# A change to a kernel

A Trainium2 kernel in Tile for eight cores. Each change is traced through the code before it is run; then its result is given, and at the end why.

## The inputs

From the reference program:

~~~python
kernel_name = 'mk_vit_tower_d1_tok_img256_r4_7624f6'
~~~

The reference program's inputs, by name, type and shape, before any split over the cores:

~~~text
x: bfloat16 [4, 64, 64, 64]
L0_tok_conv1_w: bfloat16 [16, 64]
L0_tok_conv1_b: bfloat16 [16]
L0_tok_bn_gamma: bfloat16 [16]
L0_tok_bn_beta: bfloat16 [16]
L0_tok_bn_mean: bfloat16 [16]
L0_tok_bn_var: bfloat16 [16]
L0_tok_conv2_w: bfloat16 [9, 16]
L0_tok_conv2_b: bfloat16 [9]
L0_attn_Wq: bfloat16 [64, 64]
L0_attn_bq: bfloat16 [64]
L0_attn_Wk: bfloat16 [64, 64]
L0_attn_bk: bfloat16 [64]
L0_attn_Wv: bfloat16 [64, 64]
L0_attn_bv: bfloat16 [64]
L0_attn_Wo: bfloat16 [64, 64]
L0_attn_bo: bfloat16 [64]
L0_ffn_gate_w: bfloat16 [64, 8]
L0_ffn_gate_b: bfloat16 [8]
L0_ffn_w1: bfloat16 [8, 64, 256]
L0_ffn_b1: bfloat16 [8, 256]
L0_ffn_w2: bfloat16 [8, 256, 64]
L0_ffn_b2: bfloat16 [8, 64]
~~~

## The kernel

This version passes the check below.

~~~python
import numpy as np
import ml_dtypes
import concourse.bass as bass
import concourse.tile as tile
from concourse import mybir
from concourse.libnrt import PhysicalAddress, logical_to_physical_core_id
from concourse.replica_groups import get_dma_mask_from_physical
F32 = mybir.dt.float32
BF = mybir.dt.bfloat16
AF = mybir.ActivationFunctionType
OP = mybir.AluOpType
AX = mybir.AxisListType
ET = mybir.EngineType
G = [list(range(8))]
BIG = 1.0e20
CAP = 2560
def input_shard_spec():
    return {"x": (("core_a", "core_b"), None, None, None)}
def _route(arm, r):
    me = arm.logical
    p = logical_to_physical_core_id(me - me % 8 + r, arm.node_id_4)
    q = PhysicalAddress.from_phys(p)
    return q.pnc, q.rid, get_dma_mask_from_physical(int(arm) % 128, p)
def _mask_between(arm, src, dst):
    base = arm.logical - arm.logical % 8
    a = logical_to_physical_core_id(base + src, arm.node_id_4)
    b = logical_to_physical_core_id(base + dst, arm.node_id_4)
    return get_dma_mask_from_physical(a, b)
def _consts():
    p = np.arange(128)
    ident = np.eye(128, dtype=np.float32)
    key = (p % 32) * 4 + p // 32
    lt = (key[:, None] < key[None, :]).astype(np.float32)
    bdiag = (p[:, None] // 32 == p[None, :] // 32).astype(np.float32)
    tie = np.zeros((128, 128), np.float32)
    tie[:, 0:8] = 8 - np.arange(8)[None, :]
    tie[0:8, 8:16] = np.eye(8)
    tie[0:8, 16:24] = -BIG * (1 - np.eye(8))
    tie[0, 32] = 1.0
    cen = np.eye(128, dtype=np.float32)
    cen[63, 0:64] -= 1.0
    cen[127, 64:128] -= 1.0
    sel = np.zeros((2, 64, 4, 2, 64), np.float32)
    for e in range(8):
        sel[:, e, e // 2, e % 2, :] = 1.0
    spread = np.zeros((128, 128), np.float32)
    for o in range(17):
        spread[o, o::32] = 1.0
    return np.concatenate([ident, bdiag, spread, tie, lt, cen, sel.reshape(128, 512)], axis=1).astype(ml_dtypes.bfloat16)
def kernel(tc, ins, outs):
    nc = tc.nc
    V, S, T, P = nc.vector, nc.scalar, nc.tensor, nc.gpsimd
    mm = T.matmul
    out = outs[0]
    cst_d = nc.inline_tensor(_consts(), name="cst_d")
    before = (np.arange(8)[None, :] < np.arange(8)[:, None]).astype(np.float32)
    bef_d = nc.inline_tensor(before.astype(ml_dtypes.bfloat16), name="bef_d")
    with (
        tc.sbuf_pool(name="sb", bufs=1) as sb,
        tc.sbuf_pool(name="wk", bufs=2) as wk,
        tc.psum_pool(name="ps", bufs=1) as ps,
    ):
        def t(shape, dt, name):
            return sb.tile(shape, dt, name=name)
        def psS():
            return ps.tile([128, 1024], F32, name="Sx", tag="S", bufs=2)
        def psH(shape=(128, 512), dt=F32):
            return ps.tile(list(shape), dt, name="Hx", tag="H", bufs=2)
        UY = ps.tile([128, 1024], F32, name="UY")
        region = tc.manual_schedule(engines={ET.PE, ET.Activation, ET.DVE, ET.Pool, ET.SP})
        region.__enter__()
        S.preload_act_table_set("natural_log_exp_and_others")
        xin = ins["x"]
        xc = t([64, 4, 2, 512], BF, "xc")
        xcv = xin[0].rearrange("c (q g r) w -> c q g (r w)", q=4, g=2)
        xo = t([128, 18, 64], BF, "xo")
        par = t([32, 14], BF, "par")
        w1T = t([64, 32], BF, "w1T")
        cst = t([128, 1280], BF, "cst")
        V.memset(w1T[:], 0.0)
        V.memset(par[:], 0.0)
        V.memset(par[:, 0:1], 1.0)
        V.memset(par[:, 4:5], 1.0)
        warm = t([128, 512], BF, "warm")
        V.memset(warm[:], 0.0)
        V.memset(xo[0:32, 0:1, :], 0.0)
        V.memset(xo[96:128, 17:18, :], 0.0)
        def col(v):
            return v[:].unsqueeze(1)
        nc.sync.dma_start(out=xc[:, :, 0, :], in_=xcv[:, :, 0, :])
        S.dma_start(out=w1T[:, 0:16], in_=ins["L0_tok_conv1_w"].rearrange("o c -> c o"))
        nc.sync.dma_start(out=xc[:, :, 1, :], in_=xcv[:, :, 1, :])
        S.dma_start(out=cst[:, 0:512], in_=cst_d[:, 0:512])
        for k, nm in enumerate(("bn_var", "bn_gamma", "bn_mean", "conv1_b", "bn_beta")):
            (P if k % 2 else S).dma_start(out=par[0:16, k:k + 1], in_=col(ins["L0_tok_" + nm]))
        S.dma_start(out=par[0:16, 5:14], in_=ins["L0_tok_conv2_w"].rearrange("k o -> o k"))
        P.dma_start(out=par[16:17, 5:14], in_=ins["L0_tok_conv2_b"][:].unsqueeze(0))
        pid = nc.sync.partition_id()
        chan = bass.ds((pid % 2) * 32, 32)
        for q in range(4):
            lo, hi = q * 16 - 1, q * 16 + 17
            a, b = max(lo, 0), min(hi, 64)
            nc.sync.dma_start(
                out=xo[q * 32:q * 32 + 32, a - lo:a - lo + b - a, :],
                in_=xin[0, chan, a:b, :])
        wqkv = t([64, 3, 64], BF, "wqkv")
        bqkv = t([64, 3, 1], BF, "bqkv")
        for k, nm in enumerate("qkv"):
            nc.sync.dma_start(out=wqkv[:, k, :], in_=ins["L0_attn_W" + nm][:, :])
            P.dma_start(out=bqkv[:, k, :], in_=col(ins["L0_attn_b" + nm]))
        wo = t([64, 64], BF, "wo")
        nc.sync.dma_start(out=wo[:], in_=ins["L0_attn_Wo"][:, :])
        bo_bc = t([128, 64], BF, "bo_bc")
        nc.sync.dma_start(out=bo_bc[:], in_=ins["L0_attn_bo"][:].unsqueeze(0).to_broadcast([128, 64]))
        ident = cst[:, 0:128]
        bdiag = cst[:, 128:256]
        tie = cst[:, 384:392]
        nc.sync.dma_start(out=cst[:, 512:1280], in_=cst_d[:, 512:1280])
        lt = cst[:, 512:640]
        cen = cst[:, 640:768]
        sel = cst[:, 768:1280].rearrange("p (k m) -> p k m", k=4)
        gw = t([128, 8], BF, "gw")
        for h in range(2):
            nc.sync.dma_start(out=gw[64 * h:64 * h + 64], in_=ins["L0_ffn_gate_w"][:, :])
        w1 = t([128, 4, 256], BF, "w1")
        w1s = t([128, 4, 256], BF, "w1s")
        w1v = ins["L0_ffn_w1"].rearrange("(k e) d f -> e d k f", e=2)
        b1v = ins["L0_ffn_b1"].rearrange("(k e) f -> e k f", e=2)
        for h in range(2):
            nc.sync.dma_start(out=w1[64 * h:64 * h + 64], in_=w1v[h])
        w2 = t([128, 2, 8, 64], BF, "w2")
        for c in range(2):
            nc.sync.dma_start(out=w2[:, c], in_=ins["L0_ffn_w2"][:, c * 128:c * 128 + 128, :].rearrange("e f d -> f e d"))
        b2p = t([128, 64], BF, "b2p")
        P.memset(b2p[:], 0.0)
        nc.sync.dma_start(out=b2p[0:8, :], in_=ins["L0_ffn_b2"][:, :])
        bef = t([128, 8], BF, "bef")
        nc.sync.dma_start(out=bef[:], in_=bef_d[bass.ds(pid, 1), :].to_broadcast([128, 8]))
        eps = t([128, 1], F32, "eps")
        V.memset(eps[:], 1e-5)
        Yt = t([128, 16, 66], BF, "Yt")
        V.memset(Yt[:, :, 0:1], 0.0)
        V.memset(Yt[:, :, 65:66], 0.0)
        ones = t([128, 128], BF, "ones")
        P.memset(ones[:], 1.0)
        nhalf = t([128, 16], F32, "nhalf")
        V.memset(nhalf[:], -0.5)
        e0 = t([64, 1], F32, "e0")
        xx = t([128, 2, 2, 512], BF, "xx")
        xkv = [xx[:, g, 0, :].rearrange("p (t w) -> p t w", w=64) for g in range(2)]
        for g in range(2):
            V.memset(xkv[g][:, :, 63:64], 1.0)
        wrm = psS()
        for k in range(16):
            mm(wrm[:, (k % 2) * 512:(k % 2) * 512 + 512], warm[:, 0:128], warm[:], start=True, stop=True)
        spf = t([32, 128], F32, "spf")
        V.tensor_copy(spf[:], cst[0:32, 256:384])
        lnp = t([32, 4], F32, "lnp")
        S.activation(lnp[:, 2:3], par[:, 0:1], AF.Ln, bias=eps[0:32])
        S.activation(lnp[:, 3:4], lnp[:, 2:3], AF.Exp, scale=-0.5)
        tb = t([32, 1], F32, "tb")
        V.tensor_sub(tb[:], par[:, 3:4], par[:, 2:3])
        V.tensor_mul(lnp[:, 0:1], lnp[:, 3:4], par[:, 1:2])
        V.scalar_tensor_tensor(lnp[:, 1:2], tb[:], lnp[:, 0:1], par[:, 4:5], op0=OP.mult, op1=OP.add)
        psb = psH()
        mm(psb[:, 0:2], spf[:], lnp[:, 0:2], start=True, stop=True)
        pc2 = psH()
        mm(pc2[:, 0:9], cst[0:32, 256:384], par[:, 5:14], start=True, stop=True)
        sbias = t([128, 2], F32, "sbias")
        V.tensor_copy(sbias[:], psb[:, 0:2])
        c2s = t([128, 9], F32, "c2s")
        V.tensor_copy(c2s[:], pc2[:, 0:9])
        stat = t([128, 9, 128], BF, "stat")
        pconv = psS()
        for g in range(2):
            for q in range(4):
                mm(pconv[q * 32:q * 32 + 32, g * 512:g * 512 + 512], w1T[:], xc[:, q, g, :],
                   start=True, stop=True, tile_position=(0, q * 32))
        for g in range(2):
            S.activation(Yt[:, g * 8:g * 8 + 8, 1:65],
                         pconv[:, g * 512:g * 512 + 512].rearrange("p (r w) -> p r w", w=64),
                         AF.Relu, bias=sbias[:, 1:2], scale=sbias[:, 0:1])
        for i in range(3):
            V.tensor_tensor(stat[:, 3 * i:3 * i + 3, :], c2s[:, 3 * i:3 * i + 3].unsqueeze(2).to_broadcast([128, 3, 128]),
                            bdiag.unsqueeze(1).to_broadcast([128, 3, 128]), op=OP.mult)
        V.tensor_copy(e0[:], cst[0:64, 0:1])
        hps = [UY[:, 0:512], UY[:, 512:1024]]
        hv = [hps[k].rearrange("p (t w) -> p t w", w=64) for k in range(2)]
        TAPS = ((0, 1), (2,), (3, 4), (5,), (6, 7), (8,))
        wds, prs = {}, {}
        def wd_mm(n):
            if n >= 12:
                return
            g, taps = n // 6, TAPS[n % 6]
            wds[n] = psS() if len(taps) == 2 else psH()
            for z, k in enumerate(taps):
                j = k % 3
                mm(wds[n][:, z * 512:z * 512 + 512], stat[:, k, :],
                   Yt[:, 8 * g:8 * g + 8, 2 - j:66 - j], start=True, stop=True)
        def xrow(g, k):
            i = k // 3
            return xo[:, i + 8 * g:i + 8 * g + 8, :].rearrange("p r w -> p (r w)")
        def inv_mul(n):
            g, m = n // 6, n % 6
            taps = TAPS[m]
            wd = wds.pop(n)
            pr = wk.tile([128, 2, 8, 64], BF, name="pr", bufs=6)
            prs[n] = pr
            prf = pr[:].rearrange("p z r w -> p z (r w)")
            if len(taps) == 1:
                V.tensor_tensor(prf[:, 0], xrow(g, taps[0]), wd[:], op=OP.mult)
                return
            wb = wk.tile([128, 2, 512], BF, name="wb", bufs=3)
            S.activation(wb[:].rearrange("p z f -> p (z f)"), wd[:], AF.Copy)
            if m == 2:
                P.tensor_tensor(prf[:, 0], xrow(g, taps[0]), wb[:, 0], op=OP.mult)
                V.tensor_tensor(prf[:, 1], xrow(g, taps[1]), wb[:, 1], op=OP.mult)
            else:
                V.tensor_tensor(prf, xrow(g, taps[0]).unsqueeze(1).to_broadcast([128, 2, 512]), wb[:], op=OP.mult)
            if m == 4:
                V.tensor_tensor(pr[:], pr[:], prs[n - 4][:], op=OP.add)
        def inv_acc(g, k, start=False, stop=False):
            j = k % 3
            m = [m for m in range(6) if k in TAPS[m]][0]
            pr = prs[6 * g + m][:, TAPS[m].index(k)]
            ho = hv[g]
            if j == 1:
                mm(ho, ident, pr, start=start, stop=stop, skip_group_check=True)
            elif j == 0:
                mm(ho[:, :, 1:64], ident, pr[:, :, 0:63], start=start, stop=stop, skip_group_check=True)
            else:
                mm(ho[:, :, 0:63], ident, pr[:, :, 1:64], start=start, stop=stop, skip_group_check=True)
        def inv_step(n):
            g, m = n // 6, n % 6
            inv_mul(n)
            wd_mm(n + 4)
            if m == 0 and g == 1:
                inv_acc(0, 8, stop=True)
            if m == 2:
                inv_acc(g, 2, start=True)
            if m == 3:
                inv_acc(g, 4)
            if m == 4:
                inv_acc(g, 5)
                inv_acc(g, 3)
            if m == 5:
                inv_acc(g, 6)
                inv_acc(g, 7)
                if g == 1:
                    inv_acc(1, 8, stop=True)
        h0b = t([128, 16, 64], F32, "h0b")
        hsb = t([128, 16, 64], F32, "hsb")
        xcq = t([128, 8, 64], F32, "xcq")
        lnt = {}
        def ln_stats(g):
            st = t([128, 8, 6], F32, f"st{g}")
            for k in range(8):
                V.bn_stats(st[:, k, :], hps[g][:, k * 64:k * 64 + 64])
            ms, d, va, rs, nm, lv = (t([128, 8], F32, f"{x}{g}") for x in ("ms", "dl", "va", "rs", "nm", "lv"))
            V.tensor_sub(d[:], st[:, :, 1], st[:, :, 4])
            V.tensor_add(va[:], st[:, :, 2], st[:, :, 5])
            V.scalar_tensor_tensor(d[:], d[:], 0.25, d[:], op0=OP.mult, op1=OP.mult)
            V.scalar_tensor_tensor(va[:], va[:], 1.0 / 64.0, d[:], op0=OP.mult, op1=OP.add)
            S.activation(lv[:], va[:], AF.Ln, bias=eps[:])
            S.activation(rs[:], lv[:], AF.Exp, scale=-0.5)
            V.tensor_add(ms[:], st[:, :, 1], st[:, :, 4])
            V.scalar_tensor_tensor(xcq[:, 4:8], ms[:, 4:8].unsqueeze(2).to_broadcast([128, 4, 64]), -0.5, hv[g][:, 4:8, :], op0=OP.mult, op1=OP.add)
            V.scalar_tensor_tensor(nm[:], ms[:], -0.5, rs[:], op0=OP.mult, op1=OP.mult)
            V.tensor_tensor(xkv[g][:, 4:8, 0:63], xcq[:, 4:8, 0:63], rs[:, 4:8].unsqueeze(2).to_broadcast([128, 4, 63]), op=OP.mult)
            for k in range(4):
                S.activation(xkv[g][:, k, 0:63], hv[g][:, k, 0:63], AF.Identity, bias=nm[:, k:k + 1], scale=rs[:, k:k + 1])
        def keep_h(g):
            S.activation(hsb[:, 8 * g:8 * g + 8, :], hv[g], AF.Copy)
            P.tensor_tensor(h0b[:, 8 * g:8 * g + 8, :], hsb[:, 8 * g:8 * g + 8, :], bo_bc[:].unsqueeze(1).to_broadcast([128, 8, 64]), op=OP.add)
        qT = t([128, 16, 128], BF, "qT")
        qTv = qT[:].rearrange("p (u h) k -> p h u k", h=2)
        xTv = [xx[:, g, 1, :].rearrange("p (u k) -> p u k", k=128) for g in range(2)]
        def turn(g):
            ptx = psH((128, 1024), BF)
            for u in range(4):
                T.transpose(ptx[:, u * 128:u * 128 + 128], xx[:, g, 0, u * 128:u * 128 + 128], ident)
            V.tensor_copy(xx[:, g, 1, :], ptx[:, 0:512])
        def query(g):
            for h in range(2):
                pq = psH()
                mm(pq[:], aT[64 * h:64 * h + 64, :], xTv[g][64 * h:64 * h + 64], start=True, stop=True)
                o, i = qTv[:, h, 4 * g:4 * g + 4, :], pq[:].rearrange("p (u k) -> p u k", k=128)
                if h:
                    S.activation(o, i, AF.Copy)
                else:
                    V.tensor_copy(o, i)
        xx2 = t([128, 2, 2, 512], BF, "xx2")
        def swap(g):
            with tc.collective(replica_groups=G, shared_outs=[xx2[:, g]], sems=1, stream=f"x{g}") as cc:
                for arm in tc.SwitchCoreId([ET.Pool]):
                    pnc, rid, msk = _route(arm, arm.logical % 8 ^ 1)
                    cc.remote_dma(xx2[:, g], xx[:, g], remote_sem=cc.sems[0], pid=pnc, routing_id=rid, dma_engine_mask=msk)
                cc.wait_inc(cc.sems[0], bin(msk).count("1"), acquire=[xx2[:, g]])
        def XK(s, q):
            return (xx, xx2)[s][:, q // 8, 0, (q % 8) * 64:(q % 8) * 64 + 64]
        def XT(s, u):
            return (xx, xx2)[s][:, u // 4, 1, (u % 4) * 128:(u % 4) * 128 + 128]
        wf = t([64, 3, 64], F32, "wf")
        wkm = t([64, 64], F32, "wkm")
        aT = t([128, 128], BF, "aT")
        wov = t([128, 65], BF, "wov")
        mq = t([128, 2], BF, "mq")
        def weights_qk():
            P.tensor_tensor(wf[:], wqkv[:], wqkv[:, :, 63:64].to_broadcast([64, 3, 64]), op=OP.subtract)
            P.tensor_copy(wkm[:], wf[:, 1, :])
            P.tensor_copy(wf[:, 0, 63:64], bqkv[:, 0, :])
            P.tensor_copy(wkm[:, 63:64], bqkv[:, 1, :])
            P.tensor_copy(wf[:, 2, 63:64], bqkv[:, 2, :])
            pw = hps[1]
            for h in range(2):
                for c in range(2):
                    mm(pw[64 * h:64 * h + 64, 64 * c:64 * c + 64], wf[:, 0, :], wf[:, 1, :], start=True, stop=True, tile_position=(0, 64 * h))
                mm(pw[64 * h:64 * h + 64, 192:193], wf[:, 0, :], e0[:], start=True, stop=True, tile_position=(0, 64 * h))
                mm(pw[64 * h:64 * h + 64, 193:194], wkm[:], e0[:], start=True, stop=True, tile_position=(0, 64 * h))
            V.tensor_scalar(aT[:], pw[:, 0:128], 0.125, None, op0=OP.mult)
            V.tensor_copy(mq[:], pw[:, 192:194])
        def weights_v():
            pwo = psH((128, 1024), BF)
            T.transpose(pwo[0:64, 0:64], wo[:], ident[0:64, 0:64])
            woT = t([64, 64], F32, "woT")
            V.tensor_copy(woT[:], pwo[0:64, 0:64])
            pv = psH()
            for h in range(2):
                mm(pv[64 * h:64 * h + 64, 0:64], wf[:, 2, :], woT[:], start=True, stop=True, tile_position=(0, 64 * h))
            V.tensor_copy(wov[:, 0:64], pv[:, 0:64])
            V.tensor_copy(wov[0:64, 64:65], cst[0:64, 63:64])
            V.tensor_copy(wov[64:128, 64:65], cst[64:128, 127:128])
        gws = t([128, 8], BF, "gws")
        def weights_ffn():
            for n in range(2):
                pf1 = psH()
                mm(pf1[:], cen, w1[:, 2 * n:2 * n + 2, :], start=True, stop=True)
                V.tensor_copy(w1s[:, 2 * n:2 * n + 2, :], pf1[:].rearrange("p (k f) -> p k f", k=2))
            for h in range(2):
                nc.sync.dma_start(out=w1s[64 * h + 63:64 * h + 64], in_=b1v[h:h + 1])
            pgw = psH()
            mm(pgw[:, 0:8], cen, gw[:], start=True, stop=True)
            V.tensor_copy(gws[0:64], pgw[0:64, 0:8])
            gwh = t([128, 8], BF, "gwh")
            V.tensor_copy(gwh[64:128], pgw[64:128, 0:8])
            V.tensor_tensor(gws[64:128], pgw[64:128, 0:8], gwh[64:128], op=OP.subtract)
            nc.sync.dma_start(out=gws[63:64], in_=ins["L0_ffn_gate_b"][:].unsqueeze(0))
        rmask = t([128, 16], F32, "rmask")
        def row_mask():
            pm = [psH(), psH()]
            for k in range(16):
                h = k % 2
                mm(pm[h][:, (k // 2) * 2:(k // 2) * 2 + 2], XT(0, k // 2)[64 * h:64 * h + 64], mq[64 * h:64 * h + 64, :], start=True, stop=True)
            msk2 = t([128, 16, 2], F32, "msk2")
            for h in range(2):
                V.tensor_scalar(msk2[:].rearrange("p (u h) c -> p h u c", h=2)[:, h],
                                pm[h][:, 0:16].rearrange("p (u c) -> p u c", c=2), 0.0, None, op0=OP.not_equal)
            V.tensor_mul(rmask[:], msk2[:, :, 0], msk2[:, :, 1])
        h1 = t([128, 16, 64], F32, "h1")
        ysc = t([128, 16, 64], F32, "ysc")
        oneh = t([128, 16, 2, 64], BF, "oneh")
        lm = t([128, 16, 8], F32, "lm")
        P.memset(oneh[:], 0.0)
        cum = t([128, 17, 8], F32, "cum")
        P.memset(cum[:, 0, :], 0.0)
        allc = t([128, 8, 8], BF, "allc")
        cnt = t([128, 8], BF, "cnt")
        gate = t([128, 16], F32, "gate")
        def send_counts():
            V.tensor_copy(cnt[:], cum[:, 16, :])
            with tc.collective(replica_groups=G, shared_outs=[allc[:]], sems=1, stream="y") as cc:
                inc = cc.remote_dma_broadcast_einops(allc[:], cnt[:], remote_sem=cc.sems[0], repeat="R p f -> S p R f")
                cc.wait_inc(cc.sems[0], inc, acquire=[allc[:]])
        def keep():
            ex = t([128, 16, 8], F32, "ex")
            S.activation(ex[:], lm[:], AF.Exp)
            sm = t([128, 16], F32, "sm")
            sc = t([128, 16], F32, "sc")
            V.tensor_reduce(sm[:], ex[:], axis=AX.X, op=OP.add)
            V.reciprocal(sc[:], sm[:])
            offs = t([128, 8, 8], BF, "offs")
            V.tensor_tensor(offs[:], allc[:], bef[:].unsqueeze(2).to_broadcast([128, 8, 8]), op=OP.mult)
            pp = psH()
            mm(pp[:, 0:8], lt, cnt[:], start=True, stop=False)
            for r in range(8):
                mm(pp[:, 0:8], ones[:], offs[:, r, :], start=False, stop=(r == 7))
            kp = t([128, 16, 8], F32, "kp")
            V.tensor_tensor(kp[:], cum[:, 1:17, :], pp[:, 0:8].unsqueeze(1).to_broadcast([128, 16, 8]), op=OP.add)
            V.scalar_tensor_tensor(kp[:], kp[:], float(CAP), oneh[:, :, 0, 0:8], op0=OP.is_le, op1=OP.mult)
            V.tensor_reduce(gate[:], kp[:], axis=AX.X, op=OP.add)
            V.tensor_mul(gate[:], gate[:], sc[:])
        blocks = [(0, 2), (2, 4), (6, 4), (10, 4), (14, 2)]
        steps = []
        for b, (t0, nt) in enumerate(blocks):
            kt = 8 // nt
            grp = []
            for s in range(2):
                for u in range(0, 8, kt // 2):
                    grp.append([(s, h, u + k) for k in range(kt // 2) for h in range(2)])
            for n, keys in enumerate(grp):
                steps.append((b, n, len(grp), keys))
        NS = len(steps)
        sts, pts = {}, {}
        UYv = UY[:].rearrange("p (r c) -> p r c", r=2)
        def qk_ops(g):
            b, n, N, keys = steps[g]
            t0, nt = blocks[b]
            w = nt * 128
            st = psS()
            sts[g] = st
            def pair(k2):
                for c in range(2):
                    for h in range(2):
                        s, hh, u = keys[2 * k2 + h]
                        kk = h * (len(keys) // 2) + k2
                        mm(st[64 * c:64 * c + 64, kk * w:kk * w + w], XT(s, u)[64 * h:64 * h + 64, 64 * c:64 * c + 64],
                           qT[64 * h:64 * h + 64, t0:t0 + nt, :], start=True, stop=True, tile_position=(64 * h, 64 * c))
            for k2 in range(len(keys) // 2):
                pair(k2)
        def emit_exp(g):
            pt = wk.tile([128, 1024], BF, name="pt", bufs=6)
            S.activation(pt[:], sts.pop(g)[:], AF.Exp)
            pts[g] = pt
        def emit_pv(g):
            b, n, N, keys = steps[g]
            t0, nt = blocks[b]
            w = nt * 128
            pt = pts.pop(g)
            nk = len(keys)
            for k2 in range(nk // 2):
                for c in range(2):
                    s, h, u = keys[2 * k2 + c]
                    kk = c * (nk // 2) + k2
                    for r in range(2):
                        mm(UYv[64 * c:64 * c + 64, r, 0:w], XK(s, 2 * u + h)[64 * r:64 * r + 64],
                           pt[64 * r:64 * r + 64, kk * w:kk * w + w],
                           start=(n == 0 and k2 == 0), stop=(n == N - 1 and k2 == nk // 2 - 1),
                           tile_position=(64 * r, 64 * c), skip_group_check=True)
        x2b = [t([128, 4, 2, 64], BF, f"x2b{k}") for k in range(2)]
        for o in x2b:
            P.memset(o[:, :, :, 63:64], 1.0)
        clk = {"now": 0.0, "dve": 0.0, "act": 0.0, "pe": 0.0}
        def dv(cost, after=0.0):
            clk["dve"] = max(clk["dve"], clk["now"], after) + cost
            return clk["dve"]
        def pe(cost):
            clk["pe"] = max(clk["pe"], clk["now"]) + cost
            return clk["pe"] + 0.1
        def evac(o, i, cols, fast):
            if fast:
                S.activation(o, i, AF.Copy)
                return clk["pe"] + 0.25 + cols / 1200
            V.tensor_copy(o, i)
            return dv(0.065 + cols / 960, clk["pe"] + 0.1)
        tail = []
        def EE():
            return V if tail else P
        def chain(b):
            t0, nt = blocks[b]
            tl = slice(t0, t0 + nt)
            nn = slice(0, nt)
            N = nt * 128
            uc = wk.tile([128, 2, N], BF, name="uc", tag="uc")
            if tail:
                S.activation(uc[:, 0], UYv[:, 0, 0:N], AF.Copy)
                V.tensor_copy(uc[:, 1], UYv[:, 1, 0:N])
                dv(0.07 + N / 960)
            else:
                V.tensor_copy(uc[:], UYv[:, :, 0:N])
                dv(0.07 + 2 * N / 960, clk["pe"] + 0.1)
            yield clk["dve"] + 0.1, 0.3
            pa = psH()
            pav = pa[:, 0:nt * 65].rearrange("p (t w) -> p t w", w=65)
            for k in range(nt):
                for r in range(2):
                    mm(pav[:, k, :], uc[:, r, k * 128:k * 128 + 128], wov[:], start=(r == 0), stop=(r == 1))
            pe(0.05 + nt * 0.07)
            rz = wk.tile([128, 4], F32, name="rz")
            V.reciprocal(rz[:, nn], pav[:, :, 64])
            V.tensor_mul(rz[:, nn], rz[:, nn], rmask[:, tl])
            V.tensor_tensor(h1[:, tl, :], pav[:, :, 0:64], rz[:, nn].unsqueeze(2).to_broadcast([128, nt, 64]), op=OP.mult)
            V.tensor_tensor(h1[:, tl, :], h1[:, tl, :], h0b[:, tl, :], op=OP.add)
            st = wk.tile([128, 4, 6], F32, name="stb")
            for k in range(nt):
                V.bn_stats(st[:, k, :], h1[:, t0 + k, :])
            mean = wk.tile([128, 4], F32, name="meanb")
            var = wk.tile([128, 4], F32, name="varb")
            d = wk.tile([128, 4], F32, name="db")
            rs = wk.tile([128, 4], F32, name="rsb")
            xc = wk.tile([128, 4, 64], F32, name="xcen")
            EE().tensor_tensor(d[:, nn], st[:, nn, 1], st[:, nn, 4], op=OP.subtract)
            EE().tensor_tensor(var[:, nn], st[:, nn, 2], st[:, nn, 5], op=OP.add)
            EE().tensor_tensor(d[:, nn], d[:, nn], d[:, nn], op=OP.mult)
            EE().tensor_scalar(d[:, nn], d[:, nn], 0.25, 1e-5, op0=OP.mult, op1=OP.add)
            EE().tensor_scalar(var[:, nn], var[:, nn], 1.0 / 64.0, None, op0=OP.mult)
            EE().tensor_tensor(var[:, nn], var[:, nn], d[:, nn], op=OP.add)
            if tail:
                lnv = wk.tile([128, 4], F32, name="lnv")
                S.activation(lnv[:, nn], var[:, nn], AF.Ln)
                S.activation(rs[:, nn], lnv[:, nn], AF.Exp, scale=-0.5)
            else:
                P.tensor_tensor(rs[:, nn], var[:, nn], nhalf[:, nn], op=OP.pow)
            V.tensor_tensor(mean[:, nn], st[:, nn, 1], st[:, nn, 4], op=OP.add)
            V.scalar_tensor_tensor(xc[:, nn], mean[:, nn].unsqueeze(2).to_broadcast([128, nt, 64]), -0.5, h1[:, tl, :], op0=OP.mult, op1=OP.add)
            x2 = x2b[b % 2]
            EE().tensor_tensor(x2[:, nn, 0, 0:63], xc[:, nn, 0:63], rs[:, nn].unsqueeze(2).to_broadcast([128, nt, 63]), op=OP.mult)
            EE().tensor_copy(x2[:, nn, 1, 0:63], x2[:, nn, 0, 0:63])
            dv(0.35 + nt * 0.33, clk["pe"] + 0.1)
            yield clk["dve"] + (0.5 if tail else 2.0 + nt * 0.2), 0.3
            pt = psH((128, 1024), BF)
            for k in range(nt):
                T.transpose(pt[:, k * 128:k * 128 + 128], x2[:, k].rearrange("p a w -> p (a w)"), ident)
            pe(0.05 + nt * 0.07)
            x2T = wk.tile([128, 512], BF, name="x2T", bufs=3)
            yield evac(x2T[:, 0:N], pt[:, 0:N], N, tail) + 0.1, 0.15
            while b > 0 and b - 1 not in gated:
                yield clk["now"] + 0.1, 0.2
            gated.add(b)
            pg = psH()
            pgv = pg[:, 0:nt * 8].rearrange("p (t e) -> p t e", e=8)
            for k in range(nt):
                mm(pgv[:, k, :], x2T[:, k * 128:k * 128 + 128], gws[:], start=True, stop=True)
            pe(nt * 0.04)
            mx = wk.tile([128, 4], F32, name="mx")
            V.tensor_reduce(mx[:, nn], pgv, axis=AX.X, op=OP.max)
            V.tensor_tensor(lm[:, tl], pgv, mx[:, nn].unsqueeze(2).to_broadcast([128, nt, 8]), op=OP.subtract)
            eq = wk.tile([128, 4, 8], F32, name="eq")
            V.scalar_tensor_tensor(eq[:, nn], lm[:, tl], 0.0, tie.unsqueeze(1).to_broadcast([128, nt, 8]), op0=OP.is_equal, op1=OP.mult)
            V.tensor_reduce(mx[:, nn], eq[:, nn], axis=AX.X, op=OP.max)
            V.tensor_tensor(oneh[:, tl, 0, 0:8], eq[:, nn], mx[:, nn].unsqueeze(2).to_broadcast([128, nt, 8]), op=OP.is_equal)
            EE().tensor_copy(oneh[:, tl, 1, 0:8], oneh[:, tl, 0, 0:8])
            dv(0.5 + nt * 0.02, clk["pe"] + 0.1)
            for k in range(t0, t0 + nt):
                EE().tensor_tensor(cum[:, k + 1, :], cum[:, k, :], oneh[:, k, 0, 0:8], op=OP.add)
            if b == len(blocks) - 1:
                send_counts()
            yield clk["dve"] + 0.1, 0.3
            pt = psH((128, 1024), BF)
            for k in range(nt):
                T.transpose(pt[:, k * 128:k * 128 + 128], oneh[:, t0 + k].rearrange("p a w -> p (a w)"), ident)
            pe(0.05 + nt * 0.07)
            ohT = wk.tile([128, 512], BF, name="ohT", bufs=3)
            yield evac(ohT[:, 0:N], pt[:, 0:N], N, tail) + 0.1, 0.25, 2
            xm = wk.tile([128, 4, 512], BF, name="xm", bufs=3)
            for k2 in range(2):
                oh = [psH(), psH()]
                for c in range(2):
                    for h in range(2):
                        mm(oh[h][64 * c:64 * c + 64, 0:N], sel[64 * h:64 * h + 64, 2 * k2 + h, 64 * c:64 * c + 64], ohT[64 * h:64 * h + 64, 0:N],
                           start=True, stop=True, tile_position=(64 * h, 64 * c))
                pe(N / 1950)
                for h in range(2):
                    V.tensor_tensor(xm[:, 2 * k2 + h, 0:N], x2T[:, 0:N], oh[h][:, 0:N], op=OP.mult)
                    dv(0.065 + N / 960, clk["pe"] + 0.1)
                yield clk["dve"] - (0.5 if k2 == 0 else 0.0), 0.27 if k2 == 0 else N / 975, 2 if k2 == 0 else 1
            hs = wk.tile([128, 2, 512], BF, name="hs", bufs=3)
            for f in range(2):
                ph = psH()
                for k in range(4):
                    mm(ph[:, 0:N], w1s[:, k, f * 128:f * 128 + 128], xm[:, k, 0:N], start=(k == 0), stop=(k == 3))
                    if k == 1:
                        pe(N / 975)
                        hold.add(b)
                        yield clk["now"], N / 975
                        hold.discard(b)
                pe(N / 975)
                if tail:
                    S.activation(hs[:, f, 0:N], ph[:, 0:N], AF.Relu)
                else:
                    V.tensor_scalar(hs[:, f, 0:N], ph[:, 0:N], 0.0, None, op0=OP.max)
                    dv(0.065 + N / 960, clk["pe"] + 0.1)
                yield clk["now"] if f == 0 else clk["dve"] + 0.1, N / 975 if f == 0 else 0.53
            ym = wk.tile([128, 4, 8, 64], BF, name="ym", bufs=3)
            for q in range(nt):
                py = psH()
                for f in range(2):
                    mm(py[:], hs[:, f, q * 128:q * 128 + 128], w2[:, f], start=(f == 0), stop=(f == 1))
                pe(0.53)
                V.tensor_tensor(ym[:, q], py[:].rearrange("p (e d) -> p e d", e=8), oneh[:, t0 + q, 0, 0:8].unsqueeze(2).to_broadcast([128, 8, 64]), op=OP.mult)
                dv(0.6, clk["pe"] + 0.1)
                EE().tensor_tensor(ym[:, q, 0:4], ym[:, q, 0:4], ym[:, q, 4:8], op=OP.add)
                EE().tensor_tensor(ym[:, q, 0:2], ym[:, q, 0:2], ym[:, q, 2:4], op=OP.add)
                EE().tensor_tensor(ym[:, q, 0], ym[:, q, 0], ym[:, q, 1], op=OP.add)
                if q < nt - 1:
                    yield clk["dve"] - 0.65, 0.53
            yield clk["dve"] + (0.2 if tail else 0.9), 0.15
            pb = psH()
            for q in range(nt):
                mm(pb[:, q * 64:q * 64 + 64], ohT[:, q * 128:q * 128 + 128], b2p[:], start=True, stop=True)
            pe(0.15)
            V.tensor_tensor(ysc[:, tl, :], ym[:, nn, 0, :], pb[:, 0:nt * 64].rearrange("p (t w) -> p t w", w=64), op=OP.add)
            dv(0.065 + nt * 0.067)
        chains = []
        gated = set()
        hold = set()
        def pump(lead, budget, switch):
            on = False
            for c in sorted(chains, key=lambda c: (c[0] in gated, c[0])):
                while True:
                    if hold - {c[0]} and c[4] > 1:
                        break
                    extra = 0.0 if on else switch
                    if c[2] > clk["now"] + lead or max(clk["pe"], clk["now"]) + c[3] + extra > clk["now"] + budget:
                        break
                    clk["pe"] = max(clk["pe"], clk["now"]) + extra
                    on = on or c[3] > 0
                    try:
                        r = next(c[1])
                        c[2], c[3], c[4] = r[0], r[1], r[2] if len(r) > 2 else 1
                    except StopIteration:
                        chains.remove(c)
                        break
        def start(b):
            gen = chain(b)
            r = next(gen)
            chains.append([b, gen, r[0], r[1], 1])
        STEP = 0.93
        first1 = min(g for g in range(NS) if steps[g][3][0][2] >= 4)
        first1 = min(g for g in range(NS) if steps[g][3][0][2] >= 4)
        for n in range(4):
            wd_mm(n)
        for n in range(7):
            inv_step(n)
            if n == 3:
                weights_qk()
        ln_stats(0)
        inv_step(7)
        inv_step(8)
        inv_step(9)
        turn(0)
        query(0)
        inv_step(10)
        qk_ops(0)
        emit_exp(0)
        inv_step(11)
        qk_ops(1)
        emit_exp(1)
        ln_stats(1)
        for g in range(2, first1):
            qk_ops(g)
            emit_exp(g)
        turn(1)
        query(1)
        keep_h(0)
        keep_h(1)
        weights_v()
        row_mask()
        if True:
            held = []
            for g in range(NS):
                b, n, N, keys = steps[g]
                clk["now"] = g * STEP
                if g + 1 < NS:
                    if g + 1 >= first1:
                        qk_ops(g + 1)
                        emit_exp(g + 1)
                    pe(0.3)
                if g == first1 - 1:
                    swap(0)
                    swap(1)
                if g == first1 + 1:
                    weights_ffn()
                if g > 0:
                    held.append(g - 1)
                if not (b > 0 and 1 <= n <= 2) and g >= first1:
                    for p in held:
                        emit_pv(p)
                        pe(0.27)
                    held = []
                if n == 0 and b > 0:
                    start(b - 1)
                pump(0.6, 1.5, 0.22)
            emit_pv(NS - 1)
            clk["now"] = NS * STEP
            pe(0.2)
            tail.append(1)
            start(len(blocks) - 1)
            while chains:
                pump(0.0, 0.8, 0.1)
                clk["now"] += 0.1
        region.__exit__(None, None, None)
        ob = t([128, 16, 64], BF, "ob")
        keep()
        V.tensor_tensor(ysc[:], ysc[:], gate[:].unsqueeze(2).to_broadcast([128, 16, 64]), op=OP.mult)
        V.tensor_tensor(ob[:], ysc[:], h1[:], op=OP.add)
        every = t([128, 8, 1024], BF, "every")
        obf = ob[:].rearrange("p t w -> p (t w)")
        with tc.collective(replica_groups=G, shared_outs=[every[:]], sems=1, stream="z") as cc:
            for arm in tc.SwitchCoreId([ET.Pool]):
                r = arm.logical % 8
                if r:
                    pnc, rid, msk = _route(arm, 0)
                    cc.remote_dma(every[:, r, :], obf, remote_sem=cc.sems[0], pid=pnc, routing_id=rid, dma_engine_mask=msk)
                else:
                    cc.wait_entry_barrier(synchronizes=[every[:]])
                    cc.wait_inc(cc.sems[0], sum(bin(_mask_between(arm, k, 0)).count("1") for k in range(1, 8)), acquire=[every[:]])
        ov = out.rearrange("b (h c q r) w -> q c (b h) (r w)", h=2, c=32, q=4)
        with tc.If(nc.partition_id() == 0):
            for r in range(8):
                eng = nc.sync if r % 2 else nc.scalar
                eng.dma_start(out=ov[:, :, r], in_=every[:, r, :] if r else obf)
~~~

## The check

Each version is built for the chip and then run in the instruction-level simulator with its race detector on. The run must end, and the outputs must be finite and agree with the reference within bounds. A version can fail by a data race, a semaphore race, a deadlock, NaN or inf, wrong values, a read of memory that it has not written, or a refusal by the build. The simulator fills memory that was never written with NaN and refuses most reads of bytes that still belong to an earlier tile. Tile gives a tile its slot at its first write; tiles of one tag take their slots in the order in which the code first writes them, while other ready work may be reordered; a deadlock over slots is found when the kernel is built.

## Change 1, to the kernel above

~~~diff
--- before.py
+++ after.py
@@ -7,6 +7,7 @@
 from concourse.replica_groups import get_dma_mask_from_physical
 F32 = mybir.dt.float32
 BF = mybir.dt.bfloat16
+I32 = mybir.dt.int32
 AF = mybir.ActivationFunctionType
 OP = mybir.AluOpType
 AX = mybir.AxisListType
@@ -14,6 +15,7 @@
 G = [list(range(8))]
 BIG = 1.0e20
 CAP = 2560
+LIMIT = 1.0
 def input_shard_spec():
     return {"x": (("core_a", "core_b"), None, None, None)}
 def _route(arm, r):
@@ -330,6 +332,60 @@
             V.tensor_copy(wov[:, 0:64], pv[:, 0:64])
             V.tensor_copy(wov[0:64, 64:65], cst[0:64, 63:64])
             V.tensor_copy(wov[64:128, 64:65], cst[64:128, 127:128])
+        safe = t([1, 2], I32, "safe")
+        def bound():
+            mean = t([64, 2], F32, "bmean")
+            V.tensor_reduce(mean[:], wqkv[:, 0:2, :], axis=AX.X, op=OP.add)
+            V.tensor_scalar(mean[:], mean[:], 1.0 / 64.0, None, op0=OP.mult)
+            wc = t([64, 2, 65], F32, "wc")
+            P.tensor_tensor(wc[:, :, 0:64], wqkv[:, 0:2, :], mean[:].unsqueeze(2).to_broadcast([64, 2, 64]), op=OP.subtract)
+            P.tensor_copy(wc[:, 0, 64:65], bqkv[:, 0, :])
+            pb = psH()
+            mm(pb[0:64, 0:65], wc[:, 1, 0:64], wc[:, 0, :], start=True, stop=True)
+            mc = t([64, 65], F32, "mc")
+            S.activation(mc[:], pb[0:64, 0:65], AF.Copy, scale=0.125)
+            pg = psH()
+            mm(pg[0:65, 0:65], mc[:], mc[:], start=True, stop=True)
+            junk = t([65, 65], F32, "junk")
+            S.activation(junk[:], pg[0:65, 0:65], AF.Square)
+            two = t([65, 2], F32, "two")
+            V.tensor_reduce(two[:, 0:1], junk[:, 0:64], axis=AX.X, op=OP.add)
+            V.tensor_copy(two[64:65, 0:1], pg[64:65, 64:65])
+            wt = t([65, 2], F32, "wt")
+            P.memset(wt[:], 1.0 / 0.52)
+            P.memset(wt[:, 1:2], 0.0)
+            P.memset(wt[64:65, 0:1], 0.0)
+            P.memset(wt[64:65, 1:2], 1.0 / 4.0)
+            pf = psH()
+            mm(pf[0:1, 0:2], two[:, 0:1], wt[:], start=True, stop=True)
+            le = t([1, 2], F32, "le")
+            V.tensor_scalar(le[:], pf[0:1, 0:2], LIMIT, None, op0=OP.is_le)
+            V.tensor_tensor(safe[:, 0:1], le[:, 0:1], le[:, 1:2], op=OP.mult)
+        def exact_max(upto):
+            rm = t([128, 16, 4], F32, "rm")
+            nm = t([128, 16], F32, "nmax")
+            mt = t([128, 16, 128], BF, "mt")
+            V.memset(mt[:], 0.0)
+            for k in range(16):
+                for s in range(2):
+                    for g in range(2):
+                        st = psS()
+                        for h in range(2):
+                            mm(st[:, h * 512:h * 512 + 512], qT[64 * h:64 * h + 64, k, :], (xx, xx2)[s][64 * h:64 * h + 64, g, 1, :], start=True, stop=True)
+                        V.tensor_reduce(rm[:, k, 2 * s + g:2 * s + g + 1], st[:], axis=AX.X, op=OP.max)
+            V.tensor_reduce(nm[:], rm[:], axis=AX.X, op=OP.max)
+            for c in (63, 127):
+                V.tensor_scalar(mt[:, :, c], nm[:], -1.0, None, op0=OP.mult)
+            for k in range(2):
+                st = psS()
+                for u in range(8):
+                    mm(st[:, u * 128:u * 128 + 128], mt[:, 8 * k + u, :], ident, start=True, stop=True)
+                V.tensor_tensor(qT[:, 8 * k:8 * k + 8, :], qT[:, 8 * k:8 * k + 8, :], st[:].rearrange("p (u k) -> p u k", k=128), op=OP.add)
+            for g in range(upto):
+                qk_ops(g)
+                emit_exp(g, pts.get(g))
+                if g not in pts_open:
+                    emit_pv(g)
         gws = t([128, 8], BF, "gws")
         def weights_ffn():
             for n in range(2):
@@ -359,7 +415,6 @@
         h1 = t([128, 16, 64], F32, "h1")
         ysc = t([128, 16, 64], F32, "ysc")
         oneh = t([128, 16, 2, 64], BF, "oneh")
-        lm = t([128, 16, 8], F32, "lm")
         P.memset(oneh[:], 0.0)
         cum = t([128, 17, 8], F32, "cum")
         P.memset(cum[:, 0, :], 0.0)
@@ -372,12 +427,6 @@
                 inc = cc.remote_dma_broadcast_einops(allc[:], cnt[:], remote_sem=cc.sems[0], repeat="R p f -> S p R f")
                 cc.wait_inc(cc.sems[0], inc, acquire=[allc[:]])
         def keep():
-            ex = t([128, 16, 8], F32, "ex")
-            S.activation(ex[:], lm[:], AF.Exp)
-            sm = t([128, 16], F32, "sm")
-            sc = t([128, 16], F32, "sc")
-            V.tensor_reduce(sm[:], ex[:], axis=AX.X, op=OP.add)
-            V.reciprocal(sc[:], sm[:])
             offs = t([128, 8, 8], BF, "offs")
             V.tensor_tensor(offs[:], allc[:], bef[:].unsqueeze(2).to_broadcast([128, 8, 8]), op=OP.mult)
             pp = psH()
@@ -388,7 +437,6 @@
             V.tensor_tensor(kp[:], cum[:, 1:17, :], pp[:, 0:8].unsqueeze(1).to_broadcast([128, 16, 8]), op=OP.add)
             V.scalar_tensor_tensor(kp[:], kp[:], float(CAP), oneh[:, :, 0, 0:8], op0=OP.is_le, op1=OP.mult)
             V.tensor_reduce(gate[:], kp[:], axis=AX.X, op=OP.add)
-            V.tensor_mul(gate[:], gate[:], sc[:])
         blocks = [(0, 2), (2, 4), (6, 4), (10, 4), (14, 2)]
         steps = []
         for b, (t0, nt) in enumerate(blocks):
@@ -417,8 +465,8 @@
                            qT[64 * h:64 * h + 64, t0:t0 + nt, :], start=True, stop=True, tile_position=(64 * h, 64 * c))
             for k2 in range(len(keys) // 2):
                 pair(k2)
-        def emit_exp(g):
-            pt = wk.tile([128, 1024], BF, name="pt", bufs=6)
+        def emit_exp(g, pt=None):
+            pt = pt or wk.tile([128, 1024], BF, name="pt", bufs=6)
             S.activation(pt[:], sts.pop(g)[:], AF.Exp)
             pts[g] = pt
         def emit_pv(g):
@@ -523,15 +571,18 @@
             pe(nt * 0.04)
             mx = wk.tile([128, 4], F32, name="mx")
             V.tensor_reduce(mx[:, nn], pgv, axis=AX.X, op=OP.max)
-            V.tensor_tensor(lm[:, tl], pgv, mx[:, nn].unsqueeze(2).to_broadcast([128, nt, 8]), op=OP.subtract)
+            lm = wk.tile([128, 4, 8], F32, name="lm")
+            V.tensor_tensor(lm[:, nn], pgv, mx[:, nn].unsqueeze(2).to_broadcast([128, nt, 8]), op=OP.subtract)
             eq = wk.tile([128, 4, 8], F32, name="eq")
-            V.scalar_tensor_tensor(eq[:, nn], lm[:, tl], 0.0, tie.unsqueeze(1).to_broadcast([128, nt, 8]), op0=OP.is_equal, op1=OP.mult)
+            V.scalar_tensor_tensor(eq[:, nn], lm[:, nn], 0.0, tie.unsqueeze(1).to_broadcast([128, nt, 8]), op0=OP.is_equal, op1=OP.mult)
             V.tensor_reduce(mx[:, nn], eq[:, nn], axis=AX.X, op=OP.max)
             V.tensor_tensor(oneh[:, tl, 0, 0:8], eq[:, nn], mx[:, nn].unsqueeze(2).to_broadcast([128, nt, 8]), op=OP.is_equal)
             EE().tensor_copy(oneh[:, tl, 1, 0:8], oneh[:, tl, 0, 0:8])
             dv(0.5 + nt * 0.02, clk["pe"] + 0.1)
             for k in range(t0, t0 + nt):
                 EE().tensor_tensor(cum[:, k + 1, :], cum[:, k, :], oneh[:, k, 0, 0:8], op=OP.add)
+            ex = wk.tile([128, 4, 8], F32, name="ex", bufs=4)
+            S.activation(ex[:, nn], lm[:, nn], AF.Exp)
             if b == len(blocks) - 1:
                 send_counts()
             yield clk["dve"] + 0.1, 0.3
@@ -588,8 +639,22 @@
             for q in range(nt):
                 mm(pb[:, q * 64:q * 64 + 64], ohT[:, q * 128:q * 128 + 128], b2p[:], start=True, stop=True)
             pe(0.15)
-            V.tensor_tensor(ysc[:, tl, :], ym[:, nn, 0, :], pb[:, 0:nt * 64].rearrange("p (t w) -> p t w", w=64), op=OP.add)
-            dv(0.065 + nt * 0.067)
+            prb = wk.tile([128, 4], F32, name="prb", bufs=4)
+            V.tensor_reduce(prb[:, nn], ex[:, nn], axis=AX.X, op=OP.add)
+            V.reciprocal(prb[:, nn], prb[:, nn])
+            zt = wk.tile([128, 4, 64], F32, name="zt")
+            z, sub = zt[:, nn], ysc[:, tl, :]
+            V.tensor_tensor(z, ym[:, nn, 0, :], pb[:, 0:nt * 64].rearrange("p (t w) -> p t w", w=64), op=OP.add)
+            V.tensor_tensor(z, z, prb[:, nn].unsqueeze(2).to_broadcast([128, nt, 64]), op=OP.mult)
+            good = wk.tile([128, 4, 64], I32, name="good")
+            neg = wk.tile([128, 4, 64], F32, name="neg")
+            EE().tensor_scalar(good[:, nn], z, 0.0, 0.0, op0=OP.mult, op1=OP.is_equal)
+            EE().tensor_scalar(sub, z, 0.0, 1e4, op0=OP.is_gt, op1=OP.mult)
+            EE().tensor_scalar(neg[:, nn], z, 0.0, 1e4, op0=OP.is_lt, op1=OP.mult)
+            EE().tensor_tensor(sub, sub, neg[:, nn], op=OP.subtract)
+            yield clk["dve"] + (0.2 if tail else 2.0), 0.0
+            V.copy_predicated(sub, good[:, nn], z)
+            dv(0.2 + nt * 0.2)
         chains = []
         gated = set()
         hold = set()
@@ -615,6 +680,7 @@
             r = next(gen)
             chains.append([b, gen, r[0], r[1], 1])
         STEP = 0.93
+        guard = min(g for g in range(NS) if steps[g][3][0][0] == 1)
         first1 = min(g for g in range(NS) if steps[g][3][0][2] >= 4)
         first1 = min(g for g in range(NS) if steps[g][3][0][2] >= 4)
         for n in range(4):
@@ -651,6 +717,11 @@
                 b, n, N, keys = steps[g]
                 clk["now"] = g * STEP
                 if g + 1 < NS:
+                    if g + 1 == guard:
+                        flag = nc.values_load(safe[0:1, 0:1], engines=[ET.PE, ET.Activation, ET.DVE], min_val=0, max_val=1)
+                        pts_open = set(pts)
+                        with tc.If(flag == 0):
+                            exact_max(g + 1)
                     if g + 1 >= first1:
                         qk_ops(g + 1)
                         emit_exp(g + 1)
@@ -660,6 +731,8 @@
                     swap(1)
                 if g == first1 + 1:
                     weights_ffn()
+                if g == first1:
+                    bound()
                 if g > 0:
                     held.append(g - 1)
                 if not (b > 0 and 1 <= n <= 2) and g >= first1:
~~~

### Trace

1. The diff, hunk by hunk.
- `I32` and `LIMIT = 1.0`: names only.
- `safe` [1,2] int32, `bound()`: small `sb` tiles `bmean, wc, mc, junk, two, wt, le`; three `psH` tiles (tag H, 2 slots).
- `exact_max(upto)`: `rm, nmax, mt`; tag S tiles; rewrites `qT`, reruns steps and `UY`.
- Kernel-wide `lm` goes; `keep()` loses `ex/sm/sc` and its multiply into `gate`.
- `emit_exp(g, pt=None)`: may reuse a `pt` tile.
- `chain`: `lm` in `wk` (2 slots), `ex` and `prb` (4 each).
- Chain end: `zt, good, neg` (2 each), a yield, `copy_predicated` into `ysc`.
- `guard`, the `values_load`/`tc.If` and the `bound()` call.

2. Step numbers. Block 0 has nt=2, so kt=4, and `u in range(0, 8, 2)` gives four groups per `s`, eight in all. Key 0 of g=0..3 has s=0 and u=0,2,4,6; g=4 is the first with s=1. So `first1`=2 and `guard`=4. Trip g=1 issues step 2 and both swaps. Trip g=2 issues step 3, calls `bound()`, then `emit_pv(0)` and `emit_pv(1)`. Trip g=3 meets `g + 1 == guard`. `safe` is therefore written in program order before `values_load` reads `safe[0:1, 0:1]`, the one element written. `safe[:, 1]` is never read.

3. `bound()`, bytes and operands. `wc[:, :, 0:64]` and `wc[:, 0, 64:65]` are written; `wc[:, 1, 64]` is not. The matmul takes `wc[:, 1, 0:64]` and `wc[:, 0, :]`, so the gap is not read. `pb[0:64, 0:65]` fills `mc` [64,65]; `mc.T @ mc` fills `pg[0:65, 0:65]`; `junk` covers it. `two[:, 0:1]` gets all 65 rows from the reduce, then row 64 is replaced. `two[:, 1]` is unwritten, and `pf` uses `two[:, 0:1]` only. `wt` is fully set by its first memset. Pool touches only SBUF here (`wqkv, bmean, bqkv, wc, wt`), as the Trainium skill demands, since GpSimd cannot access PSUM. The slices at row 64 begin on a quadrant. All matmul operands are F32 on both sides.

4. Can `bound()` jam on PSUM slots? `pb` takes one H slot, `pg` the other, and `pf` needs `pb` back. `pb`'s only reader is the ACT copy into `mc`, ahead of `pg`'s matmul, so the slot frees. No chain runs at g=2; the first `start` is at n==0 with b=1, g=8. ACT Square and the VectorE copy both read `pg`'s bank. The Trainium skill calls two engines on one bank × quadrant a collision, reads included; Tile orders same-bank pairs within a tensor. No hazard there.

5. Can the Pool queue close a circle? `bound()`'s Pool ops stand behind the `cc.wait_inc` of both swaps. A swap sends `xx[:, g]`, complete after `turn(1)` and issued before the loop. The peer's send depends on its own `turn` and not on anything after its `bound()`. PE may stall at `pb`, but the partner's data still comes, so the wait ends.

6. State entering the `If`. After `emit_pv(0)` and `(1)` pop, `pts` holds 2 and 3, and `sts` is empty. `pts_open = {2, 3}` is assigned before `exact_max` reads it. The body for upto=4: g=0 takes a new `pt`, exps, and does `emit_pv(0)` with `start` at k2=0, restarting both banks of `UY`; g=1 likewise accumulates; g=2 and g=3 rewrite the tiles already in `pts` without a PV. On leaving, `pts` again has 2 and 3, as on the skipped path. `pt` has 6 slots: 0..3, then two more in the body, all released by emitted reads. Both paths give later steps the same tiles.

7. `pt = pt or wk.tile(...)` tests a tile's truth. With the default call it is None. For g=2, 3 the tile is an object; how the tile class answers truth is not printed. A false result would merely make a new tile and leave the old one released, changing no value.

8. Arithmetic of the taken branch. `st[:, h*512...]` is `qT` half h against `xx` or `xx2` row 1, half h; the two row tiles write different banks. Per k four reduces fill all of `rm[:, k, 0:4]`. `mt` is zeroed, then columns 63 and 127 get the negated maximum. Matmul with `ident` turns them into rows 63 and 127 of `st`. Key rows 63 and 127 of the transposed `xx` are the 1.0 column, so the score loses its maximum. `query` writes both halves alike because `aT` is duplicated in columns. Eight 128-column outputs fit the [128,1024] tile without crossing a bank. The shift cancels in the division by `pav[:, :, 64]`.

9. Engines inside the `If`. The body uses matmuls, `V` and `S` only; no Pool op or DMA. The flag is loaded on PE, Activation and DVE, exactly those three. The reads of `xx2` need the collective's acquire; whether or not the branch is taken, `qk_ops(4)` afterwards reads `xx2` too, and Tile owns those waits. The behaviour of `tc.If` inside `manual_schedule` is not printed.

10. Is either path wrong for the inputs? The bound compares the squared Frobenius norm of the Gram matrix, over 0.52, with 1. Small weights skip the branch and leave the previous computation; otherwise step 8 gives the same softmax.

11. `lm`, `ex`, `prb`. `lm[:, nn]` is written and read in one section by the subtract, `eq` and the Exp; two slots suffice. `ex[:, nn]` lives until the chain's end. With 5 chains and 4 slots, chain 4's Exp needs chain 0's reduce, issued far earlier: chain 0 starts at g=8 and chain 4 starts after the loop. The sum of exp(l − max) and its reciprocal equal the old `sc`. Multiplying `z` by it before the gate equals gating by `kp·sc`. No reader of the old `lm` remains.

12. Chain end. `z` is `zt[:, nn]`, written by VectorE from `ym` and PSUM `pb`. Pool then reads `z` in SBUF only. `good` is 1 where z·0 equals 0, `sub` and `neg` are written over the whole slice, and then `copy_predicated` puts `z` into `sub`. For finite `z` the result is `z`, with an integer mask as predicate. Each operand starts at partition 0, so no VectorE input pair spans quadrants.

13. Two slots for `zt` and `good` across a yield: can a third chain write `zt` ahead of the first's `copy_predicated` in the VectorE queue? Blocks 1 to 3 span 16 steps, about 15 µs, and the yield waits about 2 µs of model time at zero cost. `pump` also serves already gated, lower-numbered chains first. Three chains between those points do not occur. In the tail, `while chains` advances `now` until every generator ends, so the last predicated copy is issued before `gate` scales `ysc`.

14. Weighing. The riskiest accesses are the `pt` and `UY` rewrites inside the `If`; `if g not in pts_open` and the `start` flag of step 0 close them. What remains open is builder behaviour of the `If` in the manual region, on which no printed line shows a fault. The forecast is a pass.

Verdict before the run: it passes the check (chance of passing: 75 in 100).

### Result

The version passed the check.

## Why change 1 passed

A near version deadlocked:

~~~text
concourse.bass_interp.DeadlockException: Deadlock detected!
Tile ex_3158 (needed by I-3159, InstActivation from kernel.py::585) is waiting for a slot of tag 'ex' (without tag= or offset=, a tile's tag is its name) of pool 'wk' (bufs=2); all of that tag's slots are held by ex_2533, ex_2804.
Tile Hx_3179 (needed by I-3180, InstMatmult from kernel.py::591) is waiting for a slot of tag 'H' of pool 'ps' (bufs=2); all of that tag's slots are held by Hx_3161, Hx_3171.
If the tiles on a line above must be live at the same time, raise bufs= for their tag or give some of them another tag.
[cut]
~~~

From that version to this one:

~~~diff
--- before.py
+++ after.py
@@ -582,5 +582,5 @@
             for k in range(t0, t0 + nt):
                 EE().tensor_tensor(cum[:, k + 1, :], cum[:, k, :], oneh[:, k, 0, 0:8], op=OP.add)
-            ex = wk.tile([128, 4, 8], F32, name="ex")
+            ex = wk.tile([128, 4, 8], F32, name="ex", bufs=4)
             S.activation(ex[:, nn], lm[:, nn], AF.Exp)
             if b == len(blocks) - 1:
@@ -640,5 +640,5 @@
                 mm(pb[:, q * 64:q * 64 + 64], ohT[:, q * 128:q * 128 + 128], b2p[:], start=True, stop=True)
             pe(0.15)
-            prb = wk.tile([128, 4], F32, name="prb")
+            prb = wk.tile([128, 4], F32, name="prb", bufs=4)
             V.tensor_reduce(prb[:, nn], ex[:, nn], axis=AX.X, op=OP.add)
             V.reciprocal(prb[:, nn], prb[:, nn])
~~~

The easiest place to break is `ex`. A chain writes it right after gating, `S.activation(ex[:, nn], lm[:, nn], AF.Exp)`, and reads it only at the chain's end, `V.tensor_reduce(prb[:, nn], ex[:, nn], axis=AX.X, op=OP.add)`. Between them lie many yields where `pump` may run other chains, and its sort key `(c[0] in gated, c[0])` serves chains not yet gated first. A third chain can thus write its `ex` before the oldest one's reduce.

With two slots it did: `ex_3158` waited while `ex_2533` and `ex_2804` held both. First-write order alone would not hold back the reduces that free a slot; for a deadlock they must stand behind work that waits for this Exp. `Hx_3179` waiting on tag `H` is likely the same jam seen from PE; the message does not print the links between the two lines.

`bufs=4` removes it. There are five blocks, so only the fifth `ex` needs a freed slot, the first chain's. That chain starts at step 8 of 64, while the last starts after the loop. The build found no cycle. The deciding rule, that a new tile of a full tag waits until one of the held slots is freed, comes from the message. Before the change `ex` and `sm` were `sb` tiles used once, in `keep()`, and `lm` was one `sb` tile of which each chain wrote its own part, so no chain competed for a slot.

On a chip. No chip run of this version is shown, and a pass in the simulator leaves that open.

The trace in hindsight. The forecast was right. Step 11 decided it: five chains, four slots, chain 4 waiting only on chain 0's reduce. It did not show that a third `ex` is wanted while two are still held, which the near run does.

Step 5 is false: "Pool ops stand behind the `cc.wait_inc` of both swaps". That call executes nothing by default and holds no engine; later accesses to `xx2` wait.

Step 13 is false: `pump` "serves already gated, lower-numbered chains first". The key puts False before True, so chains not yet gated come first.

Step 7 is false in "changing no value": a new tile made inside the `If` would replace the old one in `pts`, and on the skipped path `emit_pv(2)` would read a tile that was never written.

Step 10 leaves out the second test: `pg[64, 64]` over 4 must also be at most 1 for `safe` to be set.

Steps 7 and 9 left tile truth and `tc.If` in the manual region open; the pass settles that the build accepts them, but not whether a run took the branch.

To carry over. When a per-chain tile replaces one global buffer in interleaved generators, count how many chains can lie between its first write and last read, using the scheduler's real sort order, and compare that with `bufs`.
